# Re-timed input and weight loads, and late combining of the first half's last tiles, in the fused MoE–attention–MoE kernel

A Trainium2 kernel in raw Bass, reviewed for correctness before it was run.

## The reference

~~~python
import numpy as np
import jax
import jax.numpy as jnp
def _softmax(x, axis=-1):
    return jax.nn.softmax(x, axis=axis)
def _gelu(x):
    return jax.nn.gelu(x, approximate=True)
def _silu(x):
    return jax.nn.silu(x)
def _sigmoid(x):
    return jax.nn.sigmoid(x)
def _layernorm(x, axis=-1, eps=1e-05):
    m = jnp.mean(x, axis=axis, keepdims=True)
    v = jnp.var(x, axis=axis, keepdims=True)
    return (x - m) / jnp.sqrt(v + eps)
def _scatter_add(tgt, idx, src, axis=0):
    return tgt.at[idx].add(src)
def _segment_sum(src, seg, n):
    return jax.ops.segment_sum(src, seg, n)
kernel_name = 'mk_macaron_d1_jaxref_r8_6e67dc'
def setup_inputs(seed: int=0):
    np.random.seed(seed)
    _w = jnp.asarray
    def _L0_attn_setup():
        import jax, jax.numpy as jnp
        import numpy as np
        import math
        B, S, D_IN, D_KQ, D_OUT = (4, 256, 128, 128, 128)
        key = jax.random.key(seed)
        ks = jax.random.split(key, 7)
        sc = 0.02
        return {'x': jax.random.normal(ks[0], (B, S, D_IN), jnp.float32), 'Wq': jax.random.normal(ks[1], (D_KQ, D_IN), jnp.float32) * sc, 'bq': jax.random.normal(ks[2], (D_KQ,), jnp.float32) * sc, 'Wk': jax.random.normal(ks[3], (D_KQ, D_IN), jnp.float32) * sc, 'bk': jax.random.normal(ks[4], (D_KQ,), jnp.float32) * sc, 'Wv': jax.random.normal(ks[5], (D_OUT, D_IN), jnp.float32) * sc, 'bv': jax.random.normal(ks[6], (D_OUT,), jnp.float32) * sc}
    _L0_attn_in = _L0_attn_setup()
    def _L0_ffn_setup():
        import jax, jax.numpy as jnp
        import numpy as np
        N_HEADS = 4
        key = jax.random.key(seed)
        k1, k2, k3, k4 = jax.random.split(key, 4)
        dmodel, n_experts, expert_size = (128, 64, 128)
        B, S = (4, 256)
        x = jax.random.normal(k1, (B, S, dmodel), dtype=jnp.float32)
        expert_sel = jax.random.normal(k2, (n_experts, dmodel), dtype=jnp.float32) * dmodel ** (-0.5)
        keys = jax.random.normal(k3, (n_experts, dmodel, expert_size), dtype=jnp.float32) * dmodel ** (-0.5)
        values = jax.random.normal(k4, (n_experts, expert_size, dmodel), dtype=jnp.float32) * (n_experts * expert_size) ** (-0.5)
        return {'x': x, 'expert_sel': expert_sel, 'keys': keys, 'values': values}
    _L0_ffn_in = _L0_ffn_setup()
    _d = {'L0_attn_x': _L0_attn_in['x'], 'L0_attn_Wq': _L0_attn_in['Wq'], 'L0_attn_bq': _L0_attn_in['bq'], 'L0_attn_Wk': _L0_attn_in['Wk'], 'L0_attn_bk': _L0_attn_in['bk'], 'L0_attn_Wv': _L0_attn_in['Wv'], 'L0_attn_bv': _L0_attn_in['bv'], 'L0_ffn_expert_sel': _L0_ffn_in['expert_sel'], 'L0_ffn_keys': _L0_ffn_in['keys'], 'L0_ffn_values': _L0_ffn_in['values']}
    _x0 = _d['L0_attn_x']
    _d['L0_attn_x'] = jax.random.normal(jax.random.fold_in(jax.random.key(seed), 1), (4, 1024, 128), dtype=_x0.dtype)
    del _x0
    return _d
def reference(L0_attn_x, L0_attn_Wq, L0_attn_bq, L0_attn_Wk, L0_attn_bk, L0_attn_Wv, L0_attn_bv, L0_ffn_expert_sel, L0_ffn_keys, L0_ffn_values):
    def _L0_attn_ref(x, Wq, bq, Wk, bk, Wv, bv):
        import jax, jax.numpy as jnp
        import numpy as np
        import math
        B, S, D_IN, D_KQ, D_OUT = (4, 256, 128, 128, 128)
        Q = jnp.einsum('bsd,kd->bsk', x, Wq) + bq
        K = jnp.einsum('bsd,kd->bsk', x, Wk) + bk
        V = jnp.einsum('bsd,od->bso', x, Wv) + bv
        scale = 1.0 / math.sqrt(D_KQ)
        attn = jnp.einsum('bqk,bsk->bqs', Q, K) * scale
        s = attn.shape[-1]
        causal = jnp.tril(jnp.ones((s, s), dtype=bool))
        attn = jnp.where(causal[None, :, :], attn, -jnp.inf)
        attn = jax.nn.softmax(attn, axis=-1)
        Z = jnp.einsum('bqs,bso->bqo', attn, V)
        return Z
    def _L0_ffn_ref(x, expert_sel, keys, values):
        import jax, jax.numpy as jnp
        import numpy as np
        N_HEADS = 4
        B, S, d = x.shape
        n_experts = keys.shape[0]
        xf = x.reshape(-1, d)
        N = xf.shape[0]
        logits = xf @ expert_sel.T
        sel = jax.nn.sigmoid(logits)
        sel_val, sel_idx = jax.lax.top_k(sel, N_HEADS)
        gates = jnp.zeros((N, n_experts), dtype=x.dtype)
        gates = gates.at[jnp.arange(N)[:, None], sel_idx].set(sel_val)
        h = jnp.einsum('nd,kde->nke', xf, keys)
        scores = jax.nn.relu(h) * gates[:, :, None]
        out = jnp.einsum('nke,kev->nv', scores, values)
        return out.reshape(B, S, -1)
    x = L0_attn_x
    x = x + 0.5 * _L0_ffn_ref(_layernorm(x, axis=-1), L0_ffn_expert_sel, L0_ffn_keys, L0_ffn_values)
    x = x + _L0_attn_ref(_layernorm(x, axis=-1), L0_attn_Wq, L0_attn_bq, L0_attn_Wk, L0_attn_bk, L0_attn_Wv, L0_attn_bv)
    x = x + 0.5 * _L0_ffn_ref(_layernorm(x, axis=-1), L0_ffn_expert_sel, L0_ffn_keys, L0_ffn_values)
    return x
_drawn_inputs = setup_inputs
def setup_inputs(seed=0):
    import zlib
    import numpy as np
    out = dict(_drawn_inputs(seed))
    spreads = {}
    factors = {'L0_attn_Wq': 8.0, 'L0_attn_bq': 22.081, 'L0_attn_Wk': 8.0, 'L0_attn_bk': 64.0}
    for name, (base, spread) in spreads.items():
        noise = np.random.default_rng([zlib.crc32(name.encode()), seed]).standard_normal(out[name].shape)
        drawn = base * np.exp(spread * noise) if base else spread * noise
        out[name] = jnp.asarray(drawn.astype(out[name].dtype))
    for name, factor in factors.items():
        out[name] = (out[name] * factor).astype(out[name].dtype)
    return out
~~~

## The kernel before

This version passed the check below.

Parts that the change does not touch are left out, as marked.

~~~python
import concourse.bass as bass
from concourse import mybir
from contextlib import ExitStack
import math
class SelfSync:
    def __init__(self, eng, sem):
        self.eng, self.sem, self.count, self.loop_part = eng, sem, 0, None
    def did(self, instruction):
        instruction.then_inc(self.sem, 1)
        self.count += 1
    def wait(self):
        self.eng.wait_ge(self.sem, self.count if self.loop_part is None else self.loop_part + self.count)
def moe_attention_macaron_kernel(nc, x, Wq, bq, Wk, bk, Wv, bv, expert_sel, keys, values, out):
    fp32, bf16 = mybir.dt.float32, mybir.dt.bfloat16
    i32, u32 = mybir.dt.int32, mybir.dt.uint32
    ALU, ACT, AX = mybir.AluOpType, mybir.ActivationFunctionType, mybir.AxisListType
    P = 128
    B, S, D = x.shape
    E = keys.shape[0]
    TOP = 4
    NT = B * S // P
    HALVES = 2
    HT = NT // HALVES
    ROUTES = 2 * HALVES
    CH = 4
    RC = HT // CH
    BT = S // P
    BC = BT // CH
    SG = 4
    NG = -(-(HT * TOP + E - 1) // SG)
    SLOTS = NG * SG * P
    UN = 4
    YR = 8
    LAG = UN // 2
    EPS = 1e-5
    SCALE = 1.0 / math.sqrt(D)
    NEVER = -3.0e38
    LOGIT_CAP = 17.5
    ROUTE_BASE = [0, RC, 2 * RC + 2 * BC, 3 * RC + 4 * BC]
    ATT_BASE = [2 * RC, 3 * RC + 2 * BC]
# ... lines 41 to 43 left out
    with ctx:
        def sb(name, shape, dt=fp32):
            return ctx.enter_context(nc.sbuf_tensor(name, shape, dt))
        def pb(name, shape, dt=fp32):
            return ctx.enter_context(nc.psum_tensor(name, shape, dt))
        def sem(name):
            return ctx.enter_context(nc.semaphore(name))
        Xs = [nc.dram_tensor(f"sorted_in_{h}", [SLOTS, D], fp32).ap() for h in range(HALVES)]
        Ys = [nc.dram_tensor(f"sorted_out_{h}", [SLOTS, D], fp32).ap() for h in range(HALVES)]
        Xs_g = [a.rearrange("(g q p) d -> g p q d", q=SG, p=P) for a in Xs]
        Ys_g = [a.rearrange("(g q p) d -> g p q d", q=SG, p=P) for a in Ys]
        res = sb("res", [P, NT, D])
        xln = sb("xln", [P, NT, D])
        keys_sb = sb("keys_sb", [P, E, P])
        vals_sb = sb("vals_sb", [P, E, D])
# ... lines 59 to 77 left out
        eps_c = sb("eps_c", [P, 1])
        w_in = sb("w_in", [P, 4, D])
        wT = sb("wT", [P, 4, P])
        bq_c = sb("bq_c", [P, 1])
        bq_s = sb("bq_s", [P, 1])
        bk_c = sb("bk_c", [P, 1])
        bv_r = sb("bv_r", [P, D])
        stats = sb("stats", [P, 2, CH, 6])
        msum, mdif, dev2, mean, mdif2, var = (sb(n, [P, 2, CH]) for n in ("msum", "mdif", "dev2", "mean", "mdif2", "var"))
# ... lines 87 to 90 left out
        QT = sb("QT", [P, 2, S])
        KT = sb("KT", [P, 2, S])
        V = xin[:, :, :, :].rearrange("p u q d -> p (u q) d").rearrange("p (a b) d -> p a b d", a=2)
        Pm = sb("Pm", [P, 2, S])
        PT = sb("PT", [P, 2, S])
# ... lines 96 to 107 left out
        slot = sb("slot", [P, HT, 8])
        pos = sb("pos", [P, NT, TOP], u32)
        ge = sb("ge", [P, HT, TOP])
        gk = sb("gk", [P, HT, TOP])
        rank = sb("rank", [P, HT, TOP])
        above, placed, gsel = (lg[:, i * HT // 4:(i + 1) * HT // 4, :].rearrange("p u (v a b) -> p (u v) a b", a=TOP, b=TOP)
                               for i in range(3))
        gate = sb("gate", [P, NT, TOP])
        cnt_i = sb("cnt_i", [E, 1], i32)
        cnt_s = sb("cnt_s", [E, 1], i32)
# ... lines 118 to 132 left out
        def logits_place(r, c):
            if r < HALVES:
                return bank23[:, c % 2, :]
            return (bank45, bank67)[c % 2][:, 1, :]
        x_in = [sem(f"x_in{c}") for c in range(NT // CH)]
        w_loaded = sem("w_loaded")
        keys_loaded = sem("keys_loaded")
        vals_loaded = sem("vals_loaded")
# ... lines 141 to 168 left out
        rank_mm = sem("rank_mm")
        pos_ready = sem("pos_ready")
        scattered = [sem(f"scattered{h}") for h in range(HALVES)]
        xin_loaded = [sem(f"xin_loaded{s}") for s in range(UN)]
        slots_turned = sem("slots_turned")
        sxT_ready = sem("sxT_ready")
        keys_staged = sem("keys_staged")
        h_mm = sem("h_mm")
        h_ready = sem("h_ready")
        y_mm = sem("y_mm")
        y_ready = sem("y_ready")
        y_stored = [sem(f"y_stored{s}") for s in range(2)]
        gathered = [sem(f"gathered{s}") for s in range(2)]
        combined = sem("combined")
        q_mm, k_mm = sem("q_mm"), sem("k_mm")
        q_ready, k_ready, v_ready = sem("q_ready"), sem("k_ready"), sem("v_ready")
        s_mm = sem("s_mm")
        max_ready = sem("max_ready")
        exp_ready = sem("exp_ready")
        p_turned = sem("p_turned")
        pT_ready = sem("pT_ready")
        z_mm = sem("z_mm")
        z_added = sem("z_added")
        dve_self = sem("dve_self")
        out_stored = sem("out_stored")
        block = ctx.enter_context(nc.Block())
        def tile_of(buf, t):
            return buf[:, bass.ds(t, 1), :].rearrange("p o d -> p (o d)")
        def skewed(eng, r, step, lo=-2):
            for g in range(lo, 0):
                step(g, r * NG + g, g)
            if r == 0:
                for g in range(UN):
                    step(g, g, g)
            first_turn = 1 if r == 0 else 0
            with eng.Fori(first_turn, NG // UN - 1) as i:
                for u in range(UN):
                    step(None, i * UN + (r * NG + u), u)
            for g in range(NG - UN, NG):
                step(g, r * NG + g, g)
        @block.sync
        def _(sp):
            for c in range(NT // CH):
                sp.dma_start(res[:, c * CH:(c + 1) * CH, :], x_t[:, c * CH:(c + 1) * CH, :]).then_inc(x_in[c], 16)
            sp.wait_ge(zero_ready, 1)
            rows = P * zero.shape[1] // D
            for h in range(HALVES):
                for k in range(SLOTS // rows):
                    sp.dma_start(Xs[h][k * rows:(k + 1) * rows, :].rearrange("(p a) d -> p (a d)", p=P),
                                 zero[:, :]).then_inc(filled[h], 16)
                if h == 0:
                    sp.dma_start(keys_sb[:, :, :], keys.rearrange("k d e -> d k e")).then_inc(keys_loaded, 16)
                    sp.dma_start(vals_sb[:, :, :], values.rearrange("k e v -> e k v")).then_inc(vals_loaded, 16)
            def scatter_done(r):
                sp.wait_ge(scattered[r % HALVES], 16 * TOP * HT * (r // HALVES + 1))
            for r in range(ROUTES):
                h = r % HALVES
                n0 = r * NG
                def load(g, n, s, h=h):
                    if not isinstance(n, int) or n >= UN:
                        sp.wait_ge(slots_turned, n - (UN - 1))
                    sp.dma_start(xin[:, s, :, :], Xs_g[h][bass.ds(g, 1)].rearrange("o p q d -> (o p) q d")
                                 if not isinstance(g, int) else Xs_g[h][g]).then_inc(xin_loaded[s], 16)
                def store(g, n, s):
                    sp.wait_ge(y_ready, n + 1)
                    sp.dma_start(Ys_g[h][bass.ds(g, 1)].rearrange("o p q d -> (o p) q d")
                                 if not isinstance(g, int) else Ys_g[h][g],
                                 yout[:, s, :, :]).then_inc(y_stored[s], 16)
                if h == 0:
                    scatter_done(r)
                    if r >= HALVES:
                        sp.wait_ge(z_added, 2 * BT * (NT // HT))
                    for g in range(UN):
                        load(g, n0 + g, g % UN)
                if r >= HALVES:
                    sp.wait_ge(combined, HT * (r - HALVES + 1))
                for g in range(UN, UN + 2):
                    load(g, n0 + g, g % UN)
                turns = (NG - UN - 2) // UN
                with sp.Fori(0, turns) as i:
                    for u in range(UN):
                        load(i * UN + (UN + 2 + u), i * UN + (n0 + UN + 2 + u), (2 + u) % UN)
                        store(i * UN + u, i * UN + (n0 + u), u % 2)
                for g in range(turns * UN, NG):
                    if g + UN + 2 < NG:
                        load(g + UN + 2, n0 + g + UN + 2, (g + UN + 2) % UN)
                    store(g, n0 + g, g % 2)
                    if h == 0 and g == NG - 3:
                        scatter_done(r + 1)
                        for k in range(UN):
                            load(k, n0 + NG + k, k, h=1)
            for c in range(NT // CH):
                sp.wait_ge(combined, NT + (c + 1) * CH)
                sp.dma_start(out_t[:, c * CH:(c + 1) * CH, :], res[:, c * CH:(c + 1) * CH, :]).then_inc(out_stored, 16)
            sp.wait_ge(out_stored, 16 * (NT // CH))
        @block.gpsimd
        def _(gp):
# ... lines 266 to 285 left out
            def scatter(r):
# ... lines 287 to 291 left out
                for t in range(h * HT, (h + 1) * HT):
                    if t % CH == 0:
                        gp.wait_ge(pos_ready, r * RC + t % HT // CH + 1)
                    for k in range(TOP):
                        nc.gpsimd.indirect_dma_start(
# ... lines 297 to 319 left out
        def _(pe):
            def turn_sel():
                pe.wait_ge(sel_loaded, 16)
                nc.tensor.transpose(bank67[:, 0, 0:E], w_in[0:E, 3, :], ident[0:E, 0:E]).then_inc(sel_turned, 1)
            def turn_weights():
                pe.wait_ge(w_loaded, 16 * 6)
                pe.wait_ge(owner_ready, 1)
                for j in range(3):
                    last = nc.tensor.transpose(bank67[:, 0, j * P:(j + 1) * P], w_in[:, j, :], ident[:, :])
                last.then_inc(w_turned, 1)
            def turn_chunk(idx, to, tile0):
# ... lines 331 to 338 left out
            def route_logits(r, c):
                pe.wait_ge(nT_ready, ROUTE_BASE[r] + c + 1)
                if r * RC + c >= 2:
                    pe.wait_ge(logits_out, r * RC + c - 1)
                to = logits_place(r, c)
                for q in range(CH):
# ... lines 345 to 347 left out
            def route(r):
                if r >= HALVES:
                    route_turn(r, RC - 1)
                    route_logits(r, RC - 1)
                else:
                    if r == 0:
                        pe.wait_ge(const_ready, 11)
                    for c in range(RC + 1):
                        if c < RC:
                            route_turn(r, c)
                        if r == 0 and c == 0:
# ... lines 359 to 378 left out
                for j in range(2):
                    last = nc.tensor.matmul(bank45[:, j, :].rearrange("p (e t) -> p e t", t=HT), tile_rows[:, :],
                                            start_d[:, j * eh:(j + 1) * eh].unsqueeze(2).to_broadcast([E, eh, HT]),
                                            start=False, stop=True)
                last.then_inc(rank_mm, 1)
            def experts(r):
                h = r % HALVES
                regs = [pe.alloc_register(f"pe_owner{r}_{q}") for q in range(SG)]
                pe.wait_ge(owner_ready, r + 1)
                pe.wait_ge(pos_ready, (r + 1) * RC)
                if r == 0:
                    pe.wait_ge(vals_loaded, 16)
# ... lines 391 to 427 left out
            def attend(pair):
# ... lines 429 to 431 left out
                def project(c):
                    n = 2 * BC * pair + c
                    pe.wait_ge(nT_ready, base + c + 1)
                    if c == 0:
                        pe.wait_ge(owner_ready, HALVES + pair)
                    if c == 1:
                        pe.wait_ge(pos_ready, (HALVES + pair) * RC)
                    if c >= 2:
                        pe.wait_ge(q_ready, n - 1)
# ... lines 441 to 448 left out
                    last.then_inc(chunk_mm, 1)
                for c in range(2 * BC + 1):
                    if c < 2 * BC:
                        turn_chunk(base + c, bank01[:, c % 2, :], pair * HT + c * CH)
                    if c >= 1:
                        project(c - 1)
                score_bank = (bank45, bank67)
                def scores(j):
                    z, row, i = pair * 2 * BT + j, j // BT, j % BT
                    if j == 0:
                        pe.wait_ge(q_ready, 2 * BC * (pair + 1))
                        pe.wait_ge(k_ready, 2 * BC * (pair + 1))
                        pe.wait_ge(v_ready, 2 * BC * (pair + 1))
                    if j >= 2:
                        pe.wait_ge(exp_ready, z - 1)
# ... lines 464 to 487 left out
                    for n in range(i + 1):
                        last = nc.tensor.matmul(bank23[:, j % 2, 0:D], PT[:, j % 2, n * P:(n + 1) * P], V[:, row, n, :],
                                                start=(n == 0), stop=(n == i))
                    last.then_inc(z_mm, 1)
                r = HALVES + pair
                scores(0)
                scores(1)
                turn_probs(0)
                for j in range(2 * BT):
                    if j in (BT + 2, BT + 3):
                        pe.wait_ge(logits_out, r * RC + j - BT - 1)
                    if j + 2 < 2 * BT:
                        scores(j + 2)
                    if j == BT + 3:
                        pe.wait_ge(nT_ready, ROUTE_BASE[r] + 2)
                    if j + 1 < 2 * BT:
                        turn_probs(j + 1)
                    if j == BT + 2:
                        route_logits(r, 1)
                    weigh(j)
                    if j == BT:
                        route_turn(r, 0)
                    if j == BT + 1:
                        route_logits(r, 0)
                        route_turn(r, 1)
                route_turn(r, 2)
                route_logits(r, 2)
            route(0)
            turn_weights()
            route(1)
            experts(0)
            experts(1)
            attend(0)
            route(2)
            attend(1)
            route(3)
            experts(2)
            experts(3)
        @block.scalar
        def _(act):
            nc.scalar.preload_act_table_set("natural_log_exp_and_others")
            act.dma_start(w_in[0:E, 3, :], expert_sel).then_inc(sel_loaded, 16)
            for j, w in enumerate((Wq, Wk, Wv)):
                act.dma_start(w_in[:, j, :], w).then_inc(w_loaded, 16)
            act.dma_start(bq_c[:, :], bq.rearrange("(p o) -> p o", o=1)).then_inc(w_loaded, 16)
            act.dma_start(bk_c[:, :], bk.rearrange("(p o) -> p o", o=1)).then_inc(w_loaded, 16)
            act.dma_start(bv_r[:, :], bv.rearrange("(o d) -> o d", o=1).to_broadcast([P, D])).then_inc(w_loaded, 16)
            act.wait_ge(const_ready, 11)
            def sel_out():
                act.wait_ge(sel_turned, 1)
                nc.scalar.copy(wT[:, 3, 0:E], bank67[:, 0, 0:E]).then_inc(sel_ready, 1)
            def weights_out():
                act.wait_ge(w_loaded, 16 * 6)
                nc.scalar.mul(bq_s[:, :], bq_c[:, :], SCALE)
                act.wait_ge(w_turned, 1)
                nc.scalar.copy(wT[:, 0:3, :], bank67[:, 0, 0:3 * P].rearrange("p (j n) -> p j n", j=3)).then_inc(w_ready, 1)
            def inverse_spread(idx, c):
                act.wait_ge(stats_ready, idx + 1)
                nc.scalar.activation(lnv[:, c, :], var[:, c, :], ACT.Ln, bias=eps_c[:, 0:1]).then_inc(ln_ready, 1)
                act.wait_ge(ln_ready, idx + 1)
                nc.scalar.activation(rstd[:, c, :], lnv[:, c, :], ACT.Exp, scale=-0.5).then_inc(rstd_ready, 1)
            def normalise(idx, c, tile0):
                act.wait_ge(shift_ready, idx + 1)
                for q in range(CH):
                    last = nc.scalar.activation(xln[:, tile0 + q, :], res[:, tile0 + q, :], ACT.Identity,
                                                bias=shift[:, c, q:q + 1], scale=rstd[:, c, q:q + 1])
                last.then_inc(normed, 1)
            def copy_turned(idx, c, place):
                act.wait_ge(turned, idx + 1)
                if idx >= 2:
                    act.wait_ge(chunk_mm, idx - 1)
                nc.scalar.copy(nT[:, c, :], place).then_inc(nT_ready, 1)
            def norm_steps(base, chunks, tile0, after=None, once=None, late=False):
                def turned_out(c):
                    copy_turned(base + c, c % 2, bank01[:, c % 2, :])
                    if after is not None:
                        after(c)
                for c in range(chunks + 2):
                    if late and c >= 2:
                        turned_out(c - 2)
                    if c < chunks:
                        inverse_spread(base + c, c % 2)
                    if 0 <= c - 1 < chunks:
                        normalise(base + c - 1, (c - 1) % 2, tile0 + (c - 1) * CH)
                    if c == 1 and once is not None:
                        once()
                    if not late and c >= 2:
                        turned_out(c - 2)
            def route_part(r, c, part):
                idx = ROUTE_BASE[r] + c
                if part == 0:
                    inverse_spread(idx, c % 2)
                elif part == 1:
                    normalise(idx, c % 2, (r % HALVES) * HT + c * CH)
                else:
                    copy_turned(idx, c % 2, turned_place(r, c))
            def route(r):
                h = r % HALVES
                if r < HALVES:
                    norm_steps(ROUTE_BASE[r], RC, h * HT, once=sel_out if r == 0 else None)
                else:
                    route_part(r, RC - 2, 2)
                    route_part(r, RC - 1, 0)
                    route_part(r, RC - 1, 1)
                    route_part(r, RC - 1, 2)
                act.wait_ge(top_ready, (r + 1) * RC)
                if r >= 1:
                    act.wait_ge(gates_ready, r)
                nc.scalar.activation(ge[:, :, :], top[:, :, 0:TOP], ACT.Exp, scale=-1.0).then_inc(gate_exp, 1)
            def experts(r):
                def step(g, n, u):
                    if g is None or g + 2 < NG:
                        m = n + 2
                        act.wait_ge(slots_turned, m + 1)
                        if not isinstance(m, int) or m >= 2:
                            act.wait_ge(h_mm, m - 1)
                        nc.scalar.copy(sxT[:, u % 2, :], bank01[:, u % 2, :]).then_inc(sxT_ready, 1)
                    if g is None or (g >= -1 and g + 1 < NG):
                        m = n + 1
                        act.wait_ge(h_mm, m + 1)
                        if not isinstance(m, int) or m >= 2:
                            act.wait_ge(y_mm, m - 1)
                        nc.scalar.activation(hT[:, (u + 1) % 2, :], bank23[:, (u + 1) % 2, :], ACT.Relu).then_inc(h_ready, 1)
                    if g is None or g >= 0:
                        act.wait_ge(y_mm, n + 1)
                        if not isinstance(n, int):
                            act.wait_ge(y_stored[u % 2], n * 8 - 8 * (u % 2))
                        elif n >= 2:
                            act.wait_ge(y_stored[u % 2], 16 * (n // 2))
                        nc.scalar.copy(yout[:, u % 2, :, :].rearrange("p q d -> p (q d)"), bank45[:, u % 2, :]).then_inc(y_ready, 1)
                skewed(act, r, step)
            def attend(pair):
                score_bank = (bank45, bank67)
                place = ((bank67[:, 1, :], bank23[:, 0, :]), (bank45[:, 0, :], bank45[:, 1, :]))
                def project_out(c):
                    n = 2 * BC * pair + c
                    row, half = c // BC, c % BC
                    to_q, to_k = place[c % 2]
                    act.wait_ge(q_mm, n + 1)
                    nc.scalar.activation(QT[:, row, half * 512:(half + 1) * 512], to_q, ACT.Identity,
                                         bias=bq_s[:, 0:1], scale=SCALE).then_inc(q_ready, 1)
                    act.wait_ge(k_mm, n + 1)
                    nc.scalar.activation(KT[:, row, half * 512:(half + 1) * 512], to_k, ACT.Identity,
                                         bias=bk_c[:, 0:1]).then_inc(k_ready, 1)
                act.wait_ge(scattered[pair], 16 * TOP * HT)
                norm_steps(ATT_BASE[pair], 2 * BC, pair * HT, lambda c: project_out(c - 1) if c else None,
                           late=pair == 1)
                project_out(2 * BC - 1)
                def exps(j):
                    z, i = pair * 2 * BT + j, j % BT
# ... lines 638 to 678 left out
        def _(dve):
# ... lines 680 to 702 left out
            def pick(r, c):
                dve.wait_ge(logits_out, r * RC + c + 1)
                for t in range(c * CH, (c + 1) * CH):
                    last = nc.vector.max(top[:, t, :], lg[:, t, :])
                last.then_inc(top_ready, 1)
                dve.wait_ge(top_ready, r * RC + c + 1)
                for t in range(c * CH, (c + 1) * CH):
                    me.did(nc.vector.max_index(topi[:, t, :], top[:, t, :], lg[:, t, :]))
            def mark(c):
# ... lines 712 to 714 left out
                me.wait()
                me.did(nc.vector.tensor_tensor(hot[:, :, :, :], iota_e[:, :, ts].unsqueeze(1).to_broadcast([P, TOP, E, CH]),
                                               topb[:, :, :].unsqueeze(2).to_broadcast([P, TOP, E, CH]), ALU.is_equal))
                me.wait()
                me.did(nc.vector.tensor_tensor(pair, hot[:, 0:2, :, :], hot[:, 2:4, :, :], ALU.add))
# ... lines 720 to 724 left out
            def route(r):
                h = r % HALVES
                if r < HALVES:
                    for s in range(RC + 4):
                        if s < RC:
                            dve.wait_ge(x_in[h * RC + s], 16)
                            spread(ROUTE_BASE[r] + s, s % 2, h * HT + s * CH)
                        if 0 <= s - 1 < RC:
                            shifts(ROUTE_BASE[r] + s - 1, (s - 1) % 2)
                        if r == 0 and s == RC:
                            dve.wait_ge(const_ready, 11)
                            nc.vector.tensor_copy(iota_e[:, :, :], iota_ei[:, :].unsqueeze(2).to_broadcast([P, E, HT]))
                            nc.vector.tensor_copy(iota_k[:, :], iota_ei[:, 0:TOP])
                            me.did(nc.vector.tensor_copy(iota_j[:, :], iota_ji[:, :]))
# ... lines 739 to 742 left out
                else:
                    c = RC - 1
                    spread(ROUTE_BASE[r] + c, c % 2, h * HT + c * CH)
                    take(r, c - 1)
# ... lines 747 to 776 left out
                dve.wait_ge(rank_mm, r + 1)
                for c in range(RC):
                    ts = slice(c * CH, (c + 1) * CH)
                    me.did(nc.vector.scalar_tensor_tensor(prod[:, :, ts], bank45[:, :, :].rearrange("p a (e t) -> p (a e) t", t=HT)[:, :, ts],
# ... lines 781 to 792 left out
            def gates(r):
# ... lines 794 to 796 left out
                full = [P, HT, TOP, TOP]
                me.did(nc.vector.tensor_tensor(above[:, :, :, :], topi[:, :, 0:TOP].unsqueeze(2).to_broadcast(full),
                                               topi[:, :, 0:TOP].unsqueeze(3).to_broadcast(full), ALU.is_gt))
                me.wait()
                me.did(nc.vector.reciprocal(gk[:, :, :], ge[:, :, :]))
                me.did(nc.vector.tensor_reduce(rank[:, :, :], above[:, :, :, :], AX.X, ALU.add))
                me.wait()
                me.did(nc.vector.tensor_tensor(placed[:, :, :, :], rank[:, :, :].unsqueeze(2).to_broadcast(full),
                                               iota_k[:, :].unsqueeze(1).unsqueeze(3).to_broadcast(full), ALU.is_equal))
                me.wait()
                me.did(nc.vector.tensor_tensor(gsel[:, :, :, :], placed[:, :, :, :], gk[:, :, :].unsqueeze(2).to_broadcast(full),
                                               ALU.mult))
                me.wait()
                nc.vector.tensor_reduce(gate[:, h * HT:(h + 1) * HT, :], gsel[:, :, :, :], AX.X, ALU.add).then_inc(gates_ready, 1)
                dve.wait_ge(gates_ready, r + 1)
            def combine(m, tile, s, ring=None):
                if isinstance(m, int):
                    dve.wait_ge(gathered[s], 16 * TOP * (m // 2 + 1))
# ... lines 815 to 818 left out
                for k in range(TOP):
# ... lines 820 to 825 left out
                    else:
                        ins.then_inc(combined, 1)
            def combine_two(m):
                for u in (m, m + 1):
                    dve.wait_ge(gathered[u % 2], 16 * TOP * (u // 2 + 1))
# ... lines 831 to 841 left out
            def experts(r):
                h = r % HALVES
                regs = [dve.alloc_register(f"dve_owner{r}_{q}") for q in range(2 * SG)]
                dve.wait_ge(owner_ready, r + 1)
                if r == 0:
                    dve.wait_ge(keys_loaded, 16)
                def stage(n, s, g):
                    if s % 2 == 0:
                        dve.load(regs, owner[0:1, h, bass.ds(g * SG, 2 * SG)])
                    if not isinstance(n, int) or n >= UN:
                        dve.wait_ge(h_mm, n - (UN - 1))
                    for q in range(SG):
                        e = dve.snap(regs[s % 2 * SG + q], min_val=0, max_val=E - 1)
                        last = nc.vector.tensor_copy(wk[:, s, q, :], keys_sb[:, bass.ds(e, 1), :].rearrange("p o d -> p (o d)"))
                    last.then_inc(keys_staged, 1)
                def step(g, n, u):
                    if g is None or g + 2 < NG:
                        stage(n + 2, (u + 2) % UN, n - r * NG + 2)
                    if h == 1 and u % 2 == 1 and (g is None or g >= 0):
                        tile_after(g, n, u)
                def tile_after(g, n, u):
                    if g is None:
                        t = loop_turn[0] * (UN // 2) + (u // 2 - LAG)
                        combine(t + (r - 1) * HT, t, (u // 2 - LAG) % 2, t % YR)
                    elif g // 2 >= LAG:
                        t = g // 2 - LAG
                        combine((r - 1) * HT + t, t, t % 2)
                loop_turn = [None]
                first_turn = 1 if r == 0 or h == 1 else 0
                for g in range(-2, first_turn * UN):
                    step(g, r * NG + g, g)
                turns = NG // UN - 1 - first_turn
                per_turn = (UN // 2) * (TOP - 1) if h == 1 else 0
                n_before = me.count
                with dve.Fori(first_turn, first_turn + turns) as i:
                    loop_turn[0] = i
                    me.loop_part = i * per_turn - first_turn * per_turn if per_turn else None
                    for u in range(UN):
                        step(None, i * UN + (r * NG + u), u)
                me.loop_part = None
                assert me.count - n_before == per_turn
                me.count += per_turn * (turns - 1)
                for g in range(NG - UN, NG):
                    step(g, r * NG + g, g)
                if h == 1:
                    for t in range(HT - LAG, HT):
                        combine((r - 1) * HT + t, t, t % 2)
            def attend(pair, between):
                place_v = (bank23[:, 1, :], bank67[:, 0, :])
                def values_out(c):
                    n = 2 * BC * pair + c
                    dve.wait_ge(chunk_mm, ATT_BASE[pair] + c + 1)
                    nc.vector.tensor_tensor(V[:, c // BC, (c % BC) * CH:(c % BC + 1) * CH, :],
                                            place_v[c % 2].rearrange("p (q d) -> p q d", d=D),
                                            bv_r[:, :].unsqueeze(1).to_broadcast([P, CH, D]), ALU.add).then_inc(v_ready, 1)
                if pair == 0:
                    for c in range(2 * BC + 1):
                        if c < 2 * BC:
                            attend_spread(pair, c)
                        if c > 0:
                            shifts(ATT_BASE[pair] + c - 1, (c - 1) % 2)
                    values_out(0)
                    values_out(1)
                    between(-2)
                    values_out(2)
                    values_out(3)
                    between(-1)
                else:
                    combine_next(3 * CH)
                    attend_spread(pair, 2)
                    combine_next(3 * CH + 2)
                    shifts(ATT_BASE[pair] + 2, 0)
                    combine_next(4 * CH)
                    attend_spread(pair, 3)
                    values_out(0)
                    shifts(ATT_BASE[pair] + 3, 1)
                    for c in range(1, 2 * BC):
                        values_out(c)
                def largest(j):
                    dve.wait_ge(s_mm, pair * 2 * BT + j + 1)
                    src = (bank45, bank67)[j % 2][:, :, :].rearrange("p a n -> p (a n)")
                    nc.vector.tensor_reduce(nmax[:, j % 2, :], src[:, 0:(j % BT + 1) * P], AX.X, ALU.max,
                                            negate=True).then_inc(max_ready, 1)
                r = HALVES + pair
                def alongside(j):
                    def spread_chunk(c):
                        dve.wait_ge(z_added, (pair * RC + c + 1) * CH)
                        spread(ROUTE_BASE[r] + c, c % 2, pair * HT + c * CH)
                    if j == BT - 4:
                        spread_chunk(0)
                    elif j == BT - 3:
                        shifts(ROUTE_BASE[r], 0)
                    elif j == BT - 1:
                        spread_chunk(1)
                    elif j == BT:
                        shifts(ROUTE_BASE[r] + 1, 1)
                    elif j == BT + 1:
                        take(r, 0)
                    elif j == BT + 2:
                        take(r, 1)
                        pick(r, 0)
                    elif j == BT + 3:
                        spread_chunk(2)
                    elif j == BT + 4:
                        shifts(ROUTE_BASE[r] + 2, 0)
                        pick(r, 1)
                    elif j == BT + 5:
                        mark(0)
                    elif j == BT + 6:
                        mark(1)
                largest(0)
                largest(1)
                for j in range(2 * BT):
                    z = pair * 2 * BT + j
                    if j + 2 < 2 * BT:
                        largest(j + 2)
                    if j < 2:
                        dve.wait_ge(exp_ready, z + 1)
                    me.did(nc.vector.reciprocal(rinv[:, j % 2, :], rowsum[:, j % 4, :]))
                    me.wait()
                    dve.wait_ge(z_mm, z + 1)
                    nc.vector.scalar_tensor_tensor(res[:, z, :], bank23[:, j % 2, 0:D], rinv[:, j % 2, :], res[:, z, :],
                                                   ALU.mult, ALU.add).then_inc(z_added, 1)
                    between(j)
                    alongside(j)
                dve.wait_ge(z_added, 2 * BT * (pair + 1))
            done = [0]
            def combine_next(upto_n):
                while done[0] + 2 <= min(upto_n, HT):
                    combine_two(HT + done[0])
                    done[0] += 2
            route(0)
            gates(0)
            route(1)
            gates(1)
            experts(0)
            experts(1)
            attend(0, lambda j: combine_next(2 * j + 6 if j < 0 else min(4 + (j + 2) // 2, YR)))
            route(2)
            attend(1, lambda j: gates(2) if j == BT - 2 else None)
            route(3)
            experts(2)
            gates(3)
            experts(3)
            for t in range(HT):
                combine(3 * HT + t, HT + t, t % 2)
_INS = ['L0_attn_x', 'L0_attn_Wq', 'L0_attn_bq', 'L0_attn_Wk', 'L0_attn_bk', 'L0_attn_Wv', 'L0_attn_bv',
        'L0_ffn_expert_sel', 'L0_ffn_keys', 'L0_ffn_values']
def kernel(**inputs):
    import numpy as _np
    import concourse.bacc as _bacc
    from concourse import mybir as _mybir
    from concourse.bass_utils import run_bass_kernel_spmd as _run
    nc = _bacc.Bacc("TRN2", target_bir_lowering=False, num_devices=1)
    arrays, args = {}, []
    for name in _INS:
        a = _np.ascontiguousarray(inputs[name])
        arrays[f"in_{name}_dram"] = a
        args.append(nc.dram_tensor(f"in_{name}_dram", a.shape, _mybir.dt.from_np(a.dtype), kind="ExternalInput").ap())
    shape = inputs['L0_attn_x'].shape
    out = nc.dram_tensor("out_0_dram", shape, _mybir.dt.float32, kind="ExternalOutput").ap()
    moe_attention_macaron_kernel(nc, *args, out)
    r = _run(nc, [arrays], core_ids=[0])
    return r.results[0]["out_0_dram"]
~~~

## The change

The change shortens the start of the kernel and takes work off the path between the first MoE layer and attention. The first half's `x` chunks and the zero fill that its scatter needs go out first; the second half's chunks follow, and the attention weights are loaded only after the first route's normalisation. On the Vector engine, the last two combines of the first half move from the end of the expert pass into the first attention pass, just before the chunk that reads those tiles, and use the paired `combine_two`. The matching combines of the last layer are written out after `experts(3)`.

~~~diff
--- before.py
+++ after.py
@@ -207,17 +207,21 @@
             for g in range(NG - UN, NG):
                 step(g, r * NG + g, g)
         @block.sync
         def _(sp):
-            for c in range(NT // CH):
+            def load_x(c):
                 sp.dma_start(res[:, c * CH:(c + 1) * CH, :], x_t[:, c * CH:(c + 1) * CH, :]).then_inc(x_in[c], 16)
+            for c in range(RC):
+                load_x(c)
             sp.wait_ge(zero_ready, 1)
             rows = P * zero.shape[1] // D
             for h in range(HALVES):
                 for k in range(SLOTS // rows):
                     sp.dma_start(Xs[h][k * rows:(k + 1) * rows, :].rearrange("(p a) d -> p (a d)", p=P),
                                  zero[:, :]).then_inc(filled[h], 16)
                 if h == 0:
+                    for c in range(RC, NT // CH):
+                        load_x(c)
                     sp.dma_start(keys_sb[:, :, :], keys.rearrange("k d e -> d k e")).then_inc(keys_loaded, 16)
                     sp.dma_start(vals_sb[:, :, :], values.rearrange("k e v -> e k v")).then_inc(vals_loaded, 16)
             def scatter_done(r):
                 sp.wait_ge(scattered[r % HALVES], 16 * TOP * HT * (r // HALVES + 1))
@@ -526,17 +530,18 @@
         @block.scalar
         def _(act):
             nc.scalar.preload_act_table_set("natural_log_exp_and_others")
             act.dma_start(w_in[0:E, 3, :], expert_sel).then_inc(sel_loaded, 16)
-            for j, w in enumerate((Wq, Wk, Wv)):
-                act.dma_start(w_in[:, j, :], w).then_inc(w_loaded, 16)
-            act.dma_start(bq_c[:, :], bq.rearrange("(p o) -> p o", o=1)).then_inc(w_loaded, 16)
-            act.dma_start(bk_c[:, :], bk.rearrange("(p o) -> p o", o=1)).then_inc(w_loaded, 16)
-            act.dma_start(bv_r[:, :], bv.rearrange("(o d) -> o d", o=1).to_broadcast([P, D])).then_inc(w_loaded, 16)
             act.wait_ge(const_ready, 11)
             def sel_out():
                 act.wait_ge(sel_turned, 1)
                 nc.scalar.copy(wT[:, 3, 0:E], bank67[:, 0, 0:E]).then_inc(sel_ready, 1)
+            def load_weights():
+                for j, w in enumerate((Wq, Wk, Wv)):
+                    act.dma_start(w_in[:, j, :], w).then_inc(w_loaded, 16)
+                act.dma_start(bq_c[:, :], bq.rearrange("(p o) -> p o", o=1)).then_inc(w_loaded, 16)
+                act.dma_start(bk_c[:, :], bk.rearrange("(p o) -> p o", o=1)).then_inc(w_loaded, 16)
+                act.dma_start(bv_r[:, :], bv.rearrange("(o d) -> o d", o=1).to_broadcast([P, D])).then_inc(w_loaded, 16)
             def weights_out():
                 act.wait_ge(w_loaded, 16 * 6)
                 nc.scalar.mul(bq_s[:, :], bq_c[:, :], SCALE)
                 act.wait_ge(w_turned, 1)
@@ -589,8 +594,10 @@
                     route_part(r, RC - 2, 2)
                     route_part(r, RC - 1, 0)
                     route_part(r, RC - 1, 1)
                     route_part(r, RC - 1, 2)
+                if r == 0:
+                    load_weights()
                 act.wait_ge(top_ready, (r + 1) * RC)
                 if r >= 1:
                     act.wait_ge(gates_ready, r)
                 nc.scalar.activation(ge[:, :, :], top[:, :, 0:TOP], ACT.Exp, scale=-1.0).then_inc(gate_exp, 1)
@@ -882,11 +889,8 @@
                 assert me.count - n_before == per_turn
                 me.count += per_turn * (turns - 1)
                 for g in range(NG - UN, NG):
                     step(g, r * NG + g, g)
-                if h == 1:
-                    for t in range(HT - LAG, HT):
-                        combine((r - 1) * HT + t, t, t % 2)
             def attend(pair, between):
                 place_v = (bank23[:, 1, :], bank67[:, 0, :])
                 def values_out(c):
                     n = 2 * BC * pair + c
@@ -895,8 +899,11 @@
                                             place_v[c % 2].rearrange("p (q d) -> p q d", d=D),
                                             bv_r[:, :].unsqueeze(1).to_broadcast([P, CH, D]), ALU.add).then_inc(v_ready, 1)
                 if pair == 0:
                     for c in range(2 * BC + 1):
+                        if c == 2 * BC - 1:
+                            for t in range(HT - LAG, HT, 2):
+                                combine_two(t)
                         if c < 2 * BC:
                             attend_spread(pair, c)
                         if c > 0:
                             shifts(ATT_BASE[pair] + c - 1, (c - 1) % 2)
@@ -982,8 +989,10 @@
             route(3)
             experts(2)
             gates(3)
             experts(3)
+            for t in range(HT - LAG, HT):
+                combine(2 * HT + t, t, t % 2)
             for t in range(HT):
                 combine(3 * HT + t, HT + t, t % 2)
 _INS = ['L0_attn_x', 'L0_attn_Wq', 'L0_attn_bq', 'L0_attn_Wk', 'L0_attn_bk', 'L0_attn_Wv', 'L0_attn_bv',
         'L0_ffn_expert_sel', 'L0_ffn_keys', 'L0_ffn_values']
~~~

## The check

The check is the build for the chip, then a run in the instruction-level simulator with its race detector on. The run must end, and the outputs must be finite and agree with the reference within bounds. The ways it can end:

A. it passes
B. a data race: two accesses to the same memory (SBUF, PSUM or DRAM) that nothing orders, a PSUM bank conflict among them
C. a semaphore race: a wait that different increments can meet, or an increment or clear that is not ordered with a wait and can change what the wait sees
D. deadlock or hang: instructions wait on each other for ever, whether the build finds the cycle, the simulator stops, or the run times out
E. NaN or inf turns up in an output or on the way
F. wrong values: finite, but they differ from the reference by more than the check allows
G. a read of memory that was never written or still holds another tile's data, or an access out of bounds
H. the build refuses the kernel: no space, an operand or instruction that the hardware rules do not allow, or a check of the builder such as low-precision accumulation
I. the chip stops the program with an error

## The review, before the run

Sizes used below: NT=32, HT=16, CH=4, RC=4, BT=8, BC=2, NG=32, UN=4, YR=8, LAG=2.

**Deferred combine (highest risk).** In `experts(1)` the last step is g=31, and `g // 2 - LAG` gives t=13. The pass therefore now leaves `combined` at 14. `combine_two(14)` runs at `c == 2 * BC - 1`, which is c=3.
- Before it come `attend_spread(0, 0..2)` and the shifts of chunks 0 and 1. These read `res` tiles 0 to 11, all combined by then. `attend_spread(0, 3)` reads tiles 12 to 15 and comes after.
- The body of `attend_spread` is not shown. If it waited for `combined` to reach 16 at c=0, the Vector engine would block itself. Pair 1 calls it right after `combine_next(3 * CH)`, when `combined` is only 28 of 32, so its wait must be per chunk there. The natural formula is `pair * HT + (c + 1) * CH`, giving 4, 8, 12 and 16 for pair 0, and each is met in order.

**Gather counts.** `combine_two` waits for `16 * TOP * (u // 2 + 1)`, which is 512 on each `gathered` semaphore for u=14 and 15. The removed `combine` calls used the same thresholds. Ring slots 14 % 8 and 15 % 8 are 6 and 7, and 16 % 8 = 0, so indexing relative to HT would give the same slots. Existing calls pass `HT + done[0]` as both gather number and tile, which fits m=14 and tile 14.

**Cycles.**
- The shifts now ahead of the combine need `rstd_ready` from ScalarE. ScalarE needs `scattered[0]` and the end of its own `experts(1)`, which depends on `y_mm` and `y_stored`.
- None of these needs tiles 14 or 15. All `keys_staged` increments of `experts(0)` and `experts(1)` precede the attention code, and SP first waits on `combined` at r=2.
- Under the slot-reuse rule that an eight-slot ring implies, gathers 22 and 23 would wait for `combined` 15 and 16, while the Vector engine needs only gathers 14 and 15 at that point. No loop closes.

**Hazards around the combine.** It writes `res` tiles 14 and 15 while ScalarE normalises earlier tiles, so the addresses are disjoint. ScalarE reads chunk 3 only after `stats_ready` and `shift_ready` for that chunk. If `combine_two` uses scratch shared with expert buffers, the earlier `rstd_ready` wait already places ScalarE past all `y_mm` of `experts(1)`. The last `yout` stores are not covered by that, but nothing shown aliases `yout`.

**Self-sync counter.** The removed tail lay after the loop and after `me.count += per_turn * (turns - 1)`, so the loop assertion still sees 6 per turn. The moved calls count in straight-line code with `loop_part` None.

**Last layer.** `combine(2 * HT + t, t, t % 2)` for t=14 and 15 equals the old `(r - 1) * HT + t` at r=3, in the same program position. The total of `combined` is still 64, so the output waits up to `NT + 32` are met.

**x loads.** Chunks 4 to 7 now follow `zero_ready` and the `Xs[0]` fills. Each keeps its own `x_in[c]`, and route 1 waits `dve.wait_ge(x_in[h * RC + s], 16)` before `spread`. ScalarE reads `res` only behind `shift_ready`. Route 0 needs only chunks 0 to 3, issued first. The count of `filled` is unchanged.

**Weights.** Six DMAs still give `w_loaded` 96.
- PE waits for 96 in `turn_weights` after `route(0)`. ScalarE waits for 96 in `weights_out`, which cannot precede its `route(0)`, because it needs `w_turned` from PE's later `turn_weights`.
- `load_weights` stands before `act.wait_ge(top_ready, ...)` and itself waits on nothing, so PE cannot starve.
- `bv_r` is read behind `chunk_mm`, which follows PE's wait. `bk_c` is read after `weights_out`. Slot 3 of `w_in` is disjoint from slots 0 to 2.

**Numerics and build.** No new shape, dtype or PSUM use appears. The same products are added with the existing paired routine.

The place that deserves the least trust is the unseen pair of `attend_spread` and `combine_two`, now used for m below HT.

A 0.83, B 0.04, C 0.02, D 0.06, E 0.005, F 0.025, G 0.01, H 0.005, I 0.005

Forecast: A

## The result

The version passed the check.

## Which parts matter

Each of these was run through the same check:

- the change without its part at lines 220 to 220 (from `sp.dma_start(keys_sb[:, :, :], keys.rearrange("k d e -> d k e")).then_`) of the kernel before: deadlocked ("DeadlockException: Deadlock detected! / simulate(): machine quiescent with 29 timeline(s) still parked — deadlock: /   core 0 I-2325: parked on SemWait { wait: SyncWait { sync_type: semaphore, id: 125, ant_name: Some("normed"), wait_mode: sem_ge_imm, wait_value: Some(5), wait_reg: None }, receive_overhead_ns: 12 }")

## Why

Sizes: HT=16, RC=4, CH=4, NT=32, BT=8, BC=2, LAG=2.

**x chunks 4 to 7.** SP now issues them after `sp.wait_ge(zero_ready, 1)` and the first half's fills.
- Each chunk keeps its own semaphore, `.then_inc(x_in[c], 16)`, so no other DMA can meet its wait. Of these semaphores, route 0 on the Vector engine waits only for `x_in[0]` to `x_in[3]`. Route 1 waits with `dve.wait_ge(x_in[h * RC + s], 16)`, first for `x_in[4]`.
- The run with a part left out shows that the re-issue is needed. Without `for c in range(RC, NT // CH): load_x(c)`, `x_in[4]` is never incremented.
- In code order the Vector engine finishes `route(0)` and `gates(0)`, then stops at `x_in[4]` before `spread` of index 4. ScalarE's `inverse_spread` for index 4 needs `stats_ready` at 5, and `normalise` for it needs `shift_ready` at 5. So `normed` stays at 4.
- The printed wait, `normed` at 5, fits this chain. The message names no engine, so reading the waiter as PE's turn of chunk 4 is an inference.

**Weights.** All six DMAs still count into `w_loaded`, and both printed waits on it are for the full `16 * 6`. A partial count can therefore release neither.
- PE waits in `turn_weights`, after its `route(0)`. ScalarE issues `load_weights()` at the end of the normalisation steps of its own `route(0)`, before `act.wait_ge(top_ready, (r + 1) * RC)`.
- In the printed lines PE waits for `w_loaded` nowhere but in `turn_weights`. The load behind `sel_loaded`, which `turn_sel` awaits, is still issued early.
- A slip would be to issue the loads behind `weights_out`. ScalarE would then wait for 96 from DMAs that come later in its own queue and stop there for ever (not run).

**Deferred combine of tiles 14 and 15.** In `experts(1)` the last odd step is g=31, where `t = g // 2 - LAG` is 13. That leaves `combined` at 14.
- The new `for t in range(HT - LAG, HT, 2)` makes one call, `combine_two(14)`, which covers 14 and 15. Its waits, `16 * TOP * (u // 2 + 1)`, are 512 on each of the two `gathered` semaphores. The next call, `combine_two(16)` through `between(-2)`, waits for 576, so gathers are still consumed in order.
- The call sits at `c == 2 * BC - 1`, just before `attend_spread(0, 3)`, the chunk of tiles 12 to 15. One line later, chunk 3 would be spread before tiles 14 and 15 were combined: a stale read, or a Vector engine that blocks itself if `attend_spread` waits for them (not run).
- With a step of 1, `combine_two(15)` would combine tile 15 twice (not run).
- The counter assertion in `experts` stands before the removed tail, and `loop_part` is None at the new place.

**Last layer.** The removed tail also served r=3. `combine(2 * HT + t, t, t % 2)` gives numbers 46 and 47, the same as `(r - 1) * HT + t`, and still precedes number 48.
- Without it `combined` would end at 62. SP's last wait on `combined`, `NT + (c + 1) * CH` = 64, could not be met, and the output waits for c=3 to 6 would be met by the wrong tiles (not run).

**Reuse of the sorted outputs.** Before the third expert pass SP waits for `combined` at `HT * (r - HALVES + 1)` = 16, which now includes the deferred pair. It already waits there for `z_added` at 32, which comes later in the Vector engine's order, so no new cycle closes.

**Not settled.** Neither the weight move nor the combine move was run apart from the rest. The waits inside `attend_spread` and the gather code are in lines left out. The pass shows them consistent, but not how close they come to failing. No timing is shown, so whether the change gains anything is open.

## On a chip

The pass does not show that the new DMA order brings data sooner: by the DMA page of the Trainium skill, loads issued from SP and ACT share the same 16 DMA engines and completion is not first in, first out. Correctness does not lean on that order, since by the code each x chunk has its own semaphore and the printed waits on `w_loaded` are for the full 96. No chip run is shown.

## The review in hindsight

The forecast was right. The deciding step was the count that the expert pass "leaves `combined` at 14", followed by the check that chunks 0 to 2 read only tiles 0 to 11 and that `attend_spread(0, 3)` comes after the combine. With the thresholds of 512 and the unchanged total of 64, that settled the riskiest part as far as the printed lines allow.

The waits inside `attend_spread` were deduced rather than read. The review drew them from pair 1, which calls it with `combined` at 28 of 32, and called the result the natural formula. It named the place as least trusted, which was fair.

The x-load paragraph also named the wait that matters: route 1 on `x_in[h * RC + s]`. The run without the late loads stopped in a way that fits it, at `normed` 5.

## What to carry to other kernels

When a group of loads is split and part of it moved later, check that every index is still issued once and find the first wait for each moved index; here, leaving out the second group deadlocked the kernel, and the parked wait printed was on a semaphore that the missing DMA does not increment itself. When a shared tail is taken out of a function, list each call that used it and recount its totals at every new place. Where DMAs that count into one semaphore can be in flight together, check that each separately awaited one has its own semaphore, as the Trainium skill's DMA page advises, or that the wait is for a count that covers all of them; otherwise a wait can pass early.
